# Attention layers: scheduling of the relative-position row moves into the query tiles on the sync queue

A Trainium2 kernel in raw Bass, reviewed for correctness before it was run.

## The reference

~~~python
import numpy as np
import jax
import jax.numpy as jnp
def _softmax(x, axis=-1):
    return jax.nn.softmax(x, axis=axis)
def _gelu(x):
    return jax.nn.gelu(x, approximate=True)
def _silu(x):
    return jax.nn.silu(x)
def _sigmoid(x):
    return jax.nn.sigmoid(x)
def _layernorm(x, axis=-1, eps=1e-05):
    m = jnp.mean(x, axis=axis, keepdims=True)
    v = jnp.var(x, axis=axis, keepdims=True)
    return (x - m) / jnp.sqrt(v + eps)
def _scatter_add(tgt, idx, src, axis=0):
    return tgt.at[idx].add(src)
def _segment_sum(src, seg, n):
    return jax.ops.segment_sum(src, seg, n)
kernel_name = 'mk_conv_preact_d4_conv_nhwc768_r4_c496a2'
def setup_inputs(seed: int=0):
    np.random.seed(seed)
    _w = jnp.asarray
    def _rec_inputs():
        import jax
        import jax.numpy as jnp
        _gk = jax.random.key(seed)
        x = 7.572e-06 + 1 * jax.random.normal(jax.random.fold_in(_gk, 1), (16, 14, 14, 192), jnp.float32)
        return x
    x = _rec_inputs()
    def _L0_conv_setup():
        import jax, jax.numpy as jnp
        import numpy as np
        B, H, W, C = (16, 14, 14, 192)
        key = jax.random.key(seed)
        k = jax.random.split(key, 5)
        s = 0.02
        return {'x': jax.random.normal(k[0], (B, H, W, C), dtype=jnp.float32), 'Wx': jax.random.normal(k[1], (3 * C, C), dtype=jnp.float32) * s, 'bx': jnp.zeros((3 * C,), dtype=jnp.float32), 'Wh': jax.random.normal(k[2], (3 * C, C), dtype=jnp.float32) * s, 'bh': jnp.zeros((3 * C,), dtype=jnp.float32), 'Wp': jax.random.normal(k[3], (C, C), dtype=jnp.float32) * s}
    _L0_conv_all = _L0_conv_setup()
    _L0_conv_in = {k: v for k, v in _L0_conv_all.items() if k in ('Wx', 'bx', 'Wh', 'bh', 'Wp')}
    del _L0_conv_all
    def _L1_conv_setup():
        import jax, jax.numpy as jnp
        import numpy as np
        NUM_HEADS = 12
        def _rel_table(size, rel_pos):
            coords = jnp.arange(size)[:, None] - jnp.arange(size)[None, :] + (size - 1)
            return rel_pos[coords]
        key = jax.random.key(seed)
        ks = jax.random.split(key, 7)
        B, H, W, C = (1, 16, 16, 192)
        hd = C // NUM_HEADS
        return {'x': jax.random.normal(ks[0], (B, H, W, C), dtype=jnp.float32), 'qkv_w': jax.random.normal(ks[1], (C, 3 * C), dtype=jnp.float32) * 0.02, 'qkv_b': jax.random.normal(ks[2], (3 * C,), dtype=jnp.float32) * 0.02, 'proj_w': jax.random.normal(ks[3], (C, C), dtype=jnp.float32) * 0.02, 'proj_b': jax.random.normal(ks[4], (C,), dtype=jnp.float32) * 0.02, 'rel_pos_h': jax.random.normal(ks[5], (2 * H - 1, hd), dtype=jnp.float32) * 0.02, 'rel_pos_w': jax.random.normal(ks[6], (2 * W - 1, hd), dtype=jnp.float32) * 0.02}
    _L1_conv_all = _L1_conv_setup()
    _L1_conv_in = {k: v for k, v in _L1_conv_all.items() if k in ('qkv_w', 'qkv_b', 'proj_w', 'proj_b', 'rel_pos_h', 'rel_pos_w')}
    del _L1_conv_all
    def _L2_conv_setup():
        import jax, jax.numpy as jnp
        import numpy as np
        N_EXPERTS = 8
        TOP_K = 2
        HIDDEN = 192
        INTER = 512
        def _gelu(h):
            return jax.nn.gelu(h, approximate=False)
        key = jax.random.key(seed)
        ks = jax.random.split(key, 12)
        s_in = 1.0 / np.sqrt(HIDDEN)
        s_mid = 1.0 / np.sqrt(INTER)
        return {'x': jax.random.normal(ks[0], (4, 16, 16, HIDDEN), dtype=jnp.float32), 'gate_w': jax.random.normal(ks[1], (N_EXPERTS, HIDDEN), dtype=jnp.float32), 'fc1_w': jax.random.uniform(ks[2], (N_EXPERTS, INTER, HIDDEN), jnp.float32, -s_in, s_in), 'fc1_b': jax.random.uniform(ks[3], (N_EXPERTS, INTER), jnp.float32, -s_in, s_in), 'fc2_w': jax.random.uniform(ks[4], (N_EXPERTS, HIDDEN, INTER), jnp.float32, -s_mid, s_mid), 'fc2_b': jax.random.uniform(ks[5], (N_EXPERTS, HIDDEN), jnp.float32, -s_mid, s_mid), 'w1_w': jax.random.uniform(ks[6], (INTER, HIDDEN), jnp.float32, -s_in, s_in), 'w1_b': jax.random.uniform(ks[7], (INTER,), jnp.float32, -s_in, s_in), 'w3_w': jax.random.uniform(ks[8], (INTER, HIDDEN), jnp.float32, -s_in, s_in), 'w3_b': jax.random.uniform(ks[9], (INTER,), jnp.float32, -s_in, s_in), 'w2_w': jax.random.uniform(ks[10], (HIDDEN, INTER), jnp.float32, -s_mid, s_mid), 'w2_b': jax.random.uniform(ks[11], (HIDDEN,), jnp.float32, -s_mid, s_mid)}
    _L2_conv_all = _L2_conv_setup()
    _L2_conv_in = {k: v for k, v in _L2_conv_all.items() if k in ('gate_w', 'fc1_w', 'fc1_b', 'fc2_w', 'fc2_b', 'w1_w', 'w1_b', 'w3_w', 'w3_b', 'w2_w', 'w2_b')}
    del _L2_conv_all
    def _L3_conv_setup():
        import jax, jax.numpy as jnp
        import numpy as np
        B, H, W, C, NH = (100, 14, 14, 192, 12)
        HD = C // NH
        def _get_rel_pos(q_size, k_size, rel_pos):
            coords = jnp.arange(q_size)[:, None] - jnp.arange(k_size)[None, :] + (k_size - 1)
            return rel_pos[coords]
        key = jax.random.key(seed)
        ks = jax.random.split(key, 6)
        s = 0.02
        return {'hidden_states': jax.random.normal(ks[0], (B, H, W, C), jnp.float32), 'qkv_w': jax.random.normal(ks[1], (3 * C, C), jnp.float32) * s, 'qkv_b': jnp.zeros((3 * C,), jnp.float32), 'proj_w': jax.random.normal(ks[2], (C, C), jnp.float32) * s, 'proj_b': jnp.zeros((C,), jnp.float32), 'rel_pos_h': jax.random.normal(ks[3], (2 * H - 1, HD), jnp.float32) * s, 'rel_pos_w': jax.random.normal(ks[4], (2 * W - 1, HD), jnp.float32) * s}
    _L3_conv_all = _L3_conv_setup()
    _L3_conv_in = {k: v for k, v in _L3_conv_all.items() if k in ('qkv_w', 'qkv_b', 'proj_w', 'proj_b', 'rel_pos_h', 'rel_pos_w')}
    del _L3_conv_all
    return {'x': x, 'L0_conv_Wx': _L0_conv_in['Wx'], 'L0_conv_bx': _L0_conv_in['bx'], 'L0_conv_Wh': _L0_conv_in['Wh'], 'L0_conv_bh': _L0_conv_in['bh'], 'L0_conv_Wp': _L0_conv_in['Wp'], 'L1_conv_qkv_w': _L1_conv_in['qkv_w'], 'L1_conv_qkv_b': _L1_conv_in['qkv_b'], 'L1_conv_proj_w': _L1_conv_in['proj_w'], 'L1_conv_proj_b': _L1_conv_in['proj_b'], 'L1_conv_rel_pos_h': _L1_conv_in['rel_pos_h'], 'L1_conv_rel_pos_w': _L1_conv_in['rel_pos_w'], 'L2_conv_gate_w': _L2_conv_in['gate_w'], 'L2_conv_fc1_w': _L2_conv_in['fc1_w'], 'L2_conv_fc1_b': _L2_conv_in['fc1_b'], 'L2_conv_fc2_w': _L2_conv_in['fc2_w'], 'L2_conv_fc2_b': _L2_conv_in['fc2_b'], 'L2_conv_w1_w': _L2_conv_in['w1_w'], 'L2_conv_w1_b': _L2_conv_in['w1_b'], 'L2_conv_w3_w': _L2_conv_in['w3_w'], 'L2_conv_w3_b': _L2_conv_in['w3_b'], 'L2_conv_w2_w': _L2_conv_in['w2_w'], 'L2_conv_w2_b': _L2_conv_in['w2_b'], 'L3_conv_qkv_w': _L3_conv_in['qkv_w'], 'L3_conv_qkv_b': _L3_conv_in['qkv_b'], 'L3_conv_proj_w': _L3_conv_in['proj_w'], 'L3_conv_proj_b': _L3_conv_in['proj_b'], 'L3_conv_rel_pos_h': _L3_conv_in['rel_pos_h'], 'L3_conv_rel_pos_w': _L3_conv_in['rel_pos_w']}
def reference(x, L0_conv_Wx, L0_conv_bx, L0_conv_Wh, L0_conv_bh, L0_conv_Wp, L1_conv_qkv_w, L1_conv_qkv_b, L1_conv_proj_w, L1_conv_proj_b, L1_conv_rel_pos_h, L1_conv_rel_pos_w, L2_conv_gate_w, L2_conv_fc1_w, L2_conv_fc1_b, L2_conv_fc2_w, L2_conv_fc2_b, L2_conv_w1_w, L2_conv_w1_b, L2_conv_w3_w, L2_conv_w3_b, L2_conv_w2_w, L2_conv_w2_b, L3_conv_qkv_w, L3_conv_qkv_b, L3_conv_proj_w, L3_conv_proj_b, L3_conv_rel_pos_h, L3_conv_rel_pos_w):
    import jax
    import jax.numpy as jnp
    def _L0_conv_ref(x, Wx, bx, Wh, bh, Wp):
        import jax, jax.numpy as jnp
        import numpy as np
        B, H, W, C = (16, 14, 14, 192)
        b, h_, w_, c = x.shape
        n = h_ * w_
        seq = x.reshape(b, n, c)
        x_zrn = jnp.einsum('bnc,dc->bnd', seq, Wx) + bx
        x_zrn_t = jnp.transpose(x_zrn, (1, 0, 2))
        def step(h, xz):
            h_zrn = h @ Wh.T + bh
            x_z, x_r, x_n = jnp.split(xz, 3, axis=-1)
            h_z, h_r, h_n = jnp.split(h_zrn, 3, axis=-1)
            z = jax.nn.sigmoid(x_z + h_z)
            r = jax.nn.sigmoid(x_r + h_r)
            ncand = jnp.tanh(x_n + r * h_n)
            h_new = (1.0 - z) * ncand + z * h
            return (h_new, h_new)
        h0 = jnp.zeros((b, c), dtype=x.dtype)
        _, hs = jax.lax.scan(step, h0, x_zrn_t)
        y = jnp.transpose(hs, (1, 0, 2))
        y = jnp.einsum('bnc,dc->bnd', y, Wp)
        return y.reshape(b, h_, w_, c)
    def _L1_conv_ref(x, qkv_w, qkv_b, proj_w, proj_b, rel_pos_h, rel_pos_w):
        import jax, jax.numpy as jnp
        import numpy as np
        NUM_HEADS = 12
        def _rel_table(size, rel_pos):
            coords = jnp.arange(size)[:, None] - jnp.arange(size)[None, :] + (size - 1)
            return rel_pos[coords]
        B, H, W, C = x.shape
        nh = NUM_HEADS
        hd = C // nh
        scale = hd ** (-0.5)
        N = H * W
        qkv = x.reshape(B, N, C) @ qkv_w + qkv_b
        qkv = qkv.reshape(B, N, 3, nh, hd).transpose(2, 0, 3, 1, 4).reshape(3, B * nh, N, hd)
        q, k, v = (qkv[0], qkv[1], qkv[2])
        attn = jnp.einsum('bqd,bkd->bqk', q * scale, k)
        Rh = _rel_table(H, rel_pos_h)
        Rw = _rel_table(W, rel_pos_w)
        qr = q.reshape(B * nh, H, W, hd)
        rel_h = jnp.einsum('bhwc,hkc->bhwk', qr, Rh)
        rel_w = jnp.einsum('bhwc,wkc->bhwk', qr, Rw)
        bias = rel_h[..., :, None] + rel_w[..., None, :]
        attn = attn + bias.reshape(B * nh, N, N)
        attn = jax.nn.softmax(attn, axis=-1)
        out = jnp.einsum('bqk,bkd->bqd', attn, v)
        out = out.reshape(B, nh, H, W, hd).transpose(0, 2, 3, 1, 4).reshape(B, H, W, C)
        return out @ proj_w + proj_b
    def _L2_conv_ref(x, gate_w, fc1_w, fc1_b, fc2_w, fc2_b, w1_w, w1_b, w3_w, w3_b, w2_w, w2_b):
        import jax, jax.numpy as jnp
        import numpy as np
        N_EXPERTS = 8
        TOP_K = 2
        HIDDEN = 192
        INTER = 512
        def _gelu(h):
            return jax.nn.gelu(h, approximate=False)
        B, H, W, C = x.shape
        xf = x.reshape(-1, C)
        scores = jax.nn.softmax(xf @ gate_w.T, axis=-1)
        top_v, top_i = jax.lax.top_k(scores, TOP_K)
        top_v = top_v / jnp.sum(top_v, axis=-1, keepdims=True)
        out = jnp.zeros_like(xf)
        for e in range(N_EXPERTS):
            w_e = jnp.sum(jnp.where(top_i == e, top_v, 0.0), axis=-1)
            h = _gelu(xf @ fc1_w[e].T + fc1_b[e])
            y = h @ fc2_w[e].T + fc2_b[e]
            out = out + w_e[:, None] * y
        shared = _gelu(xf @ w1_w.T + w1_b) * (xf @ w3_w.T + w3_b) @ w2_w.T + w2_b
        return (out + shared).reshape(B, H, W, C)
    def _L3_conv_ref(hidden_states, qkv_w, qkv_b, proj_w, proj_b, rel_pos_h, rel_pos_w):
        import jax, jax.numpy as jnp
        import numpy as np
        B, H, W, C, NH = (100, 14, 14, 192, 12)
        HD = C // NH
        def _get_rel_pos(q_size, k_size, rel_pos):
            coords = jnp.arange(q_size)[:, None] - jnp.arange(k_size)[None, :] + (k_size - 1)
            return rel_pos[coords]
        b, h, w, c = hidden_states.shape
        scale = HD ** (-0.5)
        qkv = hidden_states.reshape(b, h * w, c) @ qkv_w.T + qkv_b
        qkv = qkv.reshape(b, h * w, 3, NH, HD).transpose(2, 0, 3, 1, 4)
        q, k, v = (qkv[0], qkv[1], qkv[2])
        Rh = _get_rel_pos(h, h, rel_pos_h)
        Rw = _get_rel_pos(w, w, rel_pos_w)
        qr = q.reshape(b, NH, h, w, HD)
        rel_h = jnp.einsum('bnhwc,hkc->bnhwk', qr, Rh)
        rel_w = jnp.einsum('bnhwc,wkc->bnhwk', qr, Rw)
        bias = (rel_h[..., :, None] + rel_w[..., None, :]).reshape(b, NH, h * w, h * w)
        attn = jnp.einsum('bnqd,bnkd->bnqk', q, k) * scale + bias
        attn = jax.nn.softmax(attn, axis=-1)
        out = jnp.einsum('bnqk,bnkd->bnqd', attn, v)
        out = out.transpose(0, 2, 1, 3).reshape(b, h, w, c)
        return out @ proj_w.T + proj_b
    def _gn(v, G=32, eps=1e-05):
        B_, H_, W_, C_ = v.shape
        g = v.reshape(B_, H_, W_, G, C_ // G)
        m = jnp.mean(g, axis=(1, 2, 4), keepdims=True)
        s = jnp.var(g, axis=(1, 2, 4), keepdims=True)
        return ((g - m) / jnp.sqrt(s + eps)).reshape(v.shape)
    def _ln_c(v, eps=1e-06):
        m = jnp.mean(v, axis=-1, keepdims=True)
        s = jnp.var(v, axis=-1, keepdims=True)
        return (v - m) / jnp.sqrt(s + eps)
    def _ln_t(v, eps=1e-05):
        m = jnp.mean(v, axis=-1, keepdims=True)
        s = jnp.var(v, axis=-1, keepdims=True)
        return (v - m) / jnp.sqrt(s + eps)
    def _to_tokens(v):
        B_, H_, W_, C_ = v.shape
        return v.reshape(B_, H_ * W_, C_)
    def _from_tokens(t, like):
        return t.reshape(like.shape)
    x = x + _L0_conv_ref(_gn(x), L0_conv_Wx, L0_conv_bx, L0_conv_Wh, L0_conv_bh, L0_conv_Wp)
    x = x + _L1_conv_ref(_gn(x), L1_conv_qkv_w, L1_conv_qkv_b, L1_conv_proj_w, L1_conv_proj_b, L1_conv_rel_pos_h, L1_conv_rel_pos_w)
    x = x + _L2_conv_ref(_gn(x), L2_conv_gate_w, L2_conv_fc1_w, L2_conv_fc1_b, L2_conv_fc2_w, L2_conv_fc2_b, L2_conv_w1_w, L2_conv_w1_b, L2_conv_w3_w, L2_conv_w3_b, L2_conv_w2_w, L2_conv_w2_b)
    x = x + _L3_conv_ref(_gn(x), L3_conv_qkv_w, L3_conv_qkv_b, L3_conv_proj_w, L3_conv_proj_b, L3_conv_rel_pos_h, L3_conv_rel_pos_w)
    return x
_drawn_inputs = setup_inputs
def setup_inputs(seed=0):
    import zlib
    import numpy as np
    out = dict(_drawn_inputs(seed))
    spreads = {'L0_conv_bx': (0.0, 0.276),
     'L0_conv_bh': (0.0, 0.507),
     'L3_conv_qkv_b': (0.0, 0.309),
     'L3_conv_proj_b': (0.0, 0.1)}
    factors = {'L0_conv_Wh': 8.0,
     'L1_conv_qkv_w': 8.0,
     'L1_conv_qkv_b': 8.0,
     'L1_conv_proj_w': 6.111,
     'L1_conv_proj_b': 7.837,
     'L1_conv_rel_pos_h': 8.0,
     'L1_conv_rel_pos_w': 8.0,
     'L2_conv_fc1_b': 4.147,
     'L2_conv_w1_b': 6.812,
     'L2_conv_w3_b': 7.163,
     'L3_conv_qkv_w': 8.0,
     'L3_conv_rel_pos_h': 8.0,
     'L3_conv_rel_pos_w': 8.0,
     'L2_conv_fc2_b': 6.142,
     'L2_conv_w2_b': 5.867}
    for name, (base, spread) in spreads.items():
        noise = np.random.default_rng([zlib.crc32(name.encode()), seed]).standard_normal(out[name].shape)
        drawn = base * np.exp(spread * noise) if base else spread * noise
        out[name] = jnp.asarray(drawn.astype(out[name].dtype))
    for name, factor in factors.items():
        out[name] = (out[name] * factor).astype(out[name].dtype)
    return out
~~~

## The kernel before

This version passed the check below.

Parts that the change does not touch are left out, as marked.

~~~python
import numpy as np
import concourse.bass as bass
from concourse import mybir
from contextlib import ExitStack
f32, f32r = mybir.dt.float32, mybir.dt.float32r
bf16, fp16 = mybir.dt.bfloat16, mybir.dt.float16
ALU = mybir.AluOpType
ACT = mybir.ActivationFunctionType
AXIS = mybir.AxisListType
B, H, W, C = 16, 14, 14, 192
T = H * W
N = B * T
CP, CB = 96, 2
HEADS, HD = 12, 16
PAIRS = HEADS // 2
G, GC = 32, C // 32
E, F = 8, 512
FB = F // 128
TB = 2 * T
NT = N // TB
TH = T // 2
HSCALE = 2048.0
EPS = 1e-5
NEG = -3.0e38
class Scope:
# ... lines 26 to 35 left out
    def sb(self, name, shape, dt=f32):
        return self.stack.enter_context(self.nc.sbuf_tensor(f"{self.tag}_{name}", shape, dt))
    def ps(self, name, banks=1):
        return self.stack.enter_context(self.nc.psum_tensor(f"{self.tag}_{name}", [128, banks, 512], f32))
    def sem(self, name):
        self.sems.append(self.nc.alloc_semaphore(f"{self.tag}_{name}"))
        return self.sems[-1]
class GroupNorm:
    CHUNK = 4
# ... lines 45 to 96 left out
    def normalize(self, dve):
# ... lines 98 to 103 left out
        for b in range(B + 1):
# ... lines 105 to 110 left out
            if b >= 1:
                self.low(dve, b - 1, 0)
    def low(self, eng, b, k):
        cols = slice(b * T, (b + 1) * T)
        eng.wait_ge(self.xh_ready, CB * b + CB)
# ... lines 116 to 118 left out
    def gpsimd(self, pool):
# ... lines 120 to 124 left out
        for b in range(B):
            self.low(pool, b, 1)
    def tensor(self, pe, mean_sums, var_sums):
        pe.wait_ge(self.avg_in, 16)
# ... lines 129 to 132 left out
    def scalar(self, act, var_sums):
# ... lines 134 to 137 left out
        for b in range(B):
            for k in range(CB):
                cols = slice(b * T, (b + 1) * T)
                act.activation(self.xh[:CP, k, cols], self.x(k, cols), ACT.Identity, scale=self.rstd[:, k, b:b + 1],
                               bias=self.shift[:, k, b:b + 1]).then_inc(self.xh_ready, 1)
def split(eng, whole, high, low, high_ready, low_ready, count):
    eng.tensor_copy(high, whole).then_inc(high_ready, 1)
    eng.wait_ge(high_ready, count + 1)
    eng.tensor_tensor(low, whole, high.bitcast(f32), ALU.subtract).then_inc(low_ready, 1)
def product3(pe, out, wh, wl, xh, xl, start=True, stop=True, blocks=CB):
    terms = [(w, x, k) for k in range(blocks) for w, x in ((wh, xh), (wl, xh), (wh, xl))]
# ... lines 149 to 241 left out
def gru(nc, gates_in, cand_in, state, w, bhn, ident32):
    STEPS = 14
    with Scope(nc, "gru") as s:
# ... lines 245 to 253 left out
        KEPT_HIGH, KEPT_LOW, NEW_HIGH, NEW_LOW = range(4)
# ... lines 255 to 268 left out
        with nc.Block() as block:
# ... lines 270 to 335 left out
                        dve.tensor_tensor(hp[:, 1 - b, KEPT_LOW, :], kept[:, b, :], hp[:, 1 - b, KEPT_HIGH, :], ALU.subtract).then_inc(kept_low, 1)
                        dve.wait_ge(new_high, t + 2)
                        dve.wait_ge(new_ready, t + 1)
                        dve.tensor_tensor(hp[:, 1 - b, NEW_LOW, :], new[:, b, :], hp[:, 1 - b, NEW_HIGH, :], ALU.subtract).then_inc(new_low, 1)
                        dve.tensor_tensor(state[:, t + 1, :, :], two(new[:, b, :]), two(kept[:, b, :]), ALU.add).then_inc(h_ready, 1)
                        dve.wait_ge(h_ready, t + 2)
                        dve.tensor_scalar(two(half[:, 1 - b, :]), state[:, t + 1, :, :], 0.5, None, ALU.mult).then_inc(half_ready, 1)
            @block.tensor
            def _(pe):
                HIGH = [(0, 0), (1, 0), (2, 1)]
                LOW = [(0, 0), (2, 1)]
                def gate(out, g, b, part):
                    for m in range(2):
                        for wi, k in HIGH if part in (KEPT_HIGH, NEW_HIGH) else LOW:
                            last = pe.matmul(out[:, b, B * m:B * m + B], wp[:, wi, g, m, :], hp[:, b, part, B * k:B * k + B],
                                             start=False, stop=True, skip_group_check=True)
                    return last
                pe.wait_ge(most_ready, 1)
                pe.matmul(ps_r[0:1, 0, :128], most[:, :], ident32[:, :], start=True, stop=True).then_inc(most_turned, 1)
                pe.wait_ge(all_ready, 1)
                pe.matmul(ps_n[:, 0, 0:1], ones[:, :], most_all[:, :], start=True, stop=True).then_inc(spread, 1)
                pe.wait_ge(weights_ready, 1)
                with pe.Fori(0, T // STEPS) as it:
                    for u in range(STEPS):
                        t, b = it * STEPS + u, u % 2
                        for p in range(3):
                            pe.matmul(ps_r[:, b, :2 * B], ident[:, :], gates_in[:, t, p, 2:4, :], start=p == 0, stop=p == 2, skip_group_check=True)
                            pe.matmul(ps_n[:, b, :2 * B], ident[:, :], bp[:, p, :, :], start=p == 0, stop=p == 2, skip_group_check=True)
                            pe.matmul(ps_z[:, b, :2 * B], ident[:, :], gates_in[:, t, p, 0:2, :], start=p == 0, stop=p == 2, skip_group_check=True)
                        pe.wait_ge(kept_high, t + 1)
                        gate(ps_r, 1, b, KEPT_HIGH)
                        gate(ps_n, 2, b, KEPT_HIGH)
                        gate(ps_z, 0, b, KEPT_HIGH)
                        pe.wait_ge(new_high, t + 1)
                        gate(ps_r, 1, b, NEW_HIGH)
                        gate(ps_n, 2, b, NEW_HIGH)
                        pe.wait_ge(kept_low, t + 1)
                        gate(ps_r, 1, b, KEPT_LOW)
                        pe.wait_ge(new_low, t + 1)
                        gate(ps_r, 1, b, NEW_LOW).then_inc(r_summed, 1)
                        gate(ps_n, 2, b, KEPT_LOW)
                        gate(ps_n, 2, b, NEW_LOW).then_inc(n_summed, 1)
                        gate(ps_z, 0, b, NEW_HIGH)
                        gate(ps_z, 0, b, KEPT_LOW)
                        gate(ps_z, 0, b, NEW_LOW).then_inc(z_summed, 1)
            @block.scalar
            def _(act):
                with act.Fori(0, T // STEPS) as it:
                    for u in range(STEPS):
                        t, b = it * STEPS + u, u % 2
                        act.wait_ge(r_summed, t + 1)
                        act.activation(tr[:, b, :], ps_r[:, b, :2 * B], ACT.Tanh, scale=unscale[:, 0:1]).then_inc(tr_ready, 1)
                        act.wait_ge(z_summed, t + 1)
                        act.activation(tz[:, b, :], ps_z[:, b, :2 * B], ACT.Tanh, scale=unscale[:, 0:1]).then_inc(tz_ready, 1)
                        act.wait_ge(cand_ready, t + 1)
                        act.activation(tn[:, b, :], cand[:, b, :], ACT.Tanh).then_inc(tn_ready, 1)
def gru_out(nc, state, wp_dram, x_sb, x_dram):
    with Scope(nc, "go") as s:
        w = s.sb("w", [128, 2, CB, CP])
        ps = s.ps("ps", 4)
        loaded, summed, added, stored = s.sem("loaded"), s.sem("summed"), s.sem("added"), s.sem("stored")
        with nc.Block() as block:
            @block.sync
            def _(sp):
                sp.dma_start(w[:, 0, :, :], wp_dram[0:128]).then_inc(loaded, 16)
                sp.dma_start(w[0:64, 1, :, :], wp_dram[128:192]).then_inc(loaded, 16)
                for n in range(NT):
                    sp.wait_ge(added, 2 * n + 2)
                    sp.dma_start(x_dram[:, :, n * TB:(n + 1) * TB], x_sb[:, :, n * TB:(n + 1) * TB]).then_inc(stored, 16)
                sp.wait_ge(stored, 16 * NT)
            @block.tensor
            def _(pe):
                pe.wait_ge(loaded, 32)
                for n in range(NT):
                    for m in range(CB):
                        i = 2 * n + m
                        if i >= 4:
                            pe.wait_ge(added, i - 3)
                        for k, rows in ((0, 128), (1, 64)):
                            last = pe.matmul(ps[:CP, i % 4, :TB], w[:rows, k, m, :],
                                             state[:rows, 1:T + 1, k, 2 * n:2 * n + 2].rearrange("p t b -> p b t"),
                                             start=k == 0, stop=k == 1)
                        last.then_inc(summed, 1)
            @block.vector
            def _(dve):
                for n in range(NT):
                    for m in range(CB):
                        i = 2 * n + m
                        dve.wait_ge(summed, i + 1)
                        x = x_sb[:, m, n * TB:(n + 1) * TB]
                        dve.scalar_tensor_tensor(x, ps[:CP, i % 4, :TB], 1.0 / HSCALE, x, ALU.mult, ALU.add).then_inc(added, 1)
def gru_layer(nc, ins, x_in, y_out):
    with Scope(nc, "l0") as s:
        x_sb = s.sb("x", [CP, CB, N])
        with Scope(nc, "l0g") as s3:
            gates_in = s3.sb("gates_in", [128, T, 3, 4, B], bf16)
            cand_in = s3.sb("cand_in", [128, T, 2, B])
            wh, ident, bhn = s3.sb("wh", [128, CB, 3, 2, 128]), s3.sb("ident", [128, 128]), s3.sb("bhn", [128, 2])
            with Scope(nc, "l0n") as s2:
                xh, xl = s2.sb("xh", [CP, CB, N], f32r), s2.sb("xl", [CP, CB, N], f32r)
                gru_inputs(nc, x_in, ins["group_avg"], x_sb, xh, xl, ins["wx"], ins["bx"], ins["bh"], gates_in, cand_in,
                           [(wh[:, :, :, :, :], ins["wh"]), (ident[:, :], ins["ident128"]), (bhn[:, :], ins["bhn"])])
            with Scope(nc, "l0s") as s2:
                state = s2.sb("state", [128, T + 1, 2, B])
                gru(nc, gates_in, cand_in, state, wh, bhn, ident)
                gru_out(nc, state, ins["wp"], x_sb, y_out)
def attention(nc, tag, x_in, group_avg, xh, xl, v, wv_dram, bv_dram, w_dram, signs_dram, rel_dram, sel_dram, ident_dram, products, sums):
    ITEMS = NT + H
    ITEMS_OF_STEP = [0] + 4 * [1] + 9 * [2] + 2 * [0]
    LAG = 4
    EARLY = 12
    QK_MOVES, REL_MOVES = 12 * 16, 8 * 16
    with Scope(nc, tag) as s:
        qk = s.sb("qk", [128, N], f32r)
        q = [s.sb("q_a", [128, N], f32r), s.sb("q_b", [128, N], f32r)]
        k = [s.sb("k_a", [128, N], f32r), s.sb("k_b", [128, N], f32r)]
        rel = s.sb("rel", [128, N], f32r)
        vs = s.sb("vs", [128, 2 * B, 2, 33], f32r)
        w = s.sb("w", [CP + 1, PAIRS, CB, 128])
        wh, wl = s.sb("wh", [CP + 1, CB, 128], f32r), s.sb("wl", [CP + 1, CB, 128], f32r)
        wvh, wvl = s.sb("wvh", [CP, CB, C], f32r), s.sb("wvl", [CP, CB, C], f32r)
        signs = s.sb("signs", [128, 2])
        rh, rl = s.sb("rh", [128, H + W, 28], f32r), s.sb("rl", [128, H + W, 28], f32r)
        ident = s.sb("ident", [128, TH])
        hx = s.sb("hx", [128, 2, TB], f32r)
        mx = s.sb("mx", [128, 2, 4])
        mt = s.sb("mt", [128, 2, 64])
        p32, ph, pl = s.sb("p32", [128, 2, 2, TB]), s.sb("ph", [128, 4, 2, TB], f32r), s.sb("pl", [128, 2, 2, TB], f32r)
        o = s.sb("o", [33, 2, 2, TB])
        sel = s.sb("sel", [128, T])
        ps = s.ps("ps", 8)
        S_BANK, ITEM_BANK, T_BANK, O_BANK = 0, 2, 3, 7
        FIRST_BANKS, V_BANK = 4, 6
        def item_bank(p, n):
            return ITEM_BANK + n % FIRST_BANKS if isinstance(p, int) and p == 0 else ITEM_BANK
        norm = GroupNorm(s, lambda block, cols: q[block][:CP, cols].bitcast(f32), xh, xl, one_row=True,
                         place=v[:CP, :, :].rearrange("p i c -> p (i c)"))
        wv, bias_v = p32[:CP, 0, :, :C], p32[:TH, 1, 0, :C]
        mean_sums, var_sums = ps[:CP, 0, :CB * B], ps[:CP, 1, :CB * B]
        rw = rel[:, :(H + W) * 28].bitcast(f32).rearrange("p (n c) -> p n c", c=28)
        loaded, sel_in, const_ready, zeroed, q_zero = (s.sem(n) for n in ("loaded", "sel_in", "const_ready", "zeroed", "q_zero"))
        rh_ready, rl_ready, wh_ready, wl_ready = (s.sem(n) for n in ("rh_ready", "rl_ready", "wh_ready", "wl_ready"))
        vh_ready, vl_ready = s.sem("vh_ready"), s.sem("vl_ready")
        wv_in, wvh_ready, wvl_ready, v_summed, v_ready = (s.sem(n) for n in ("wv_in", "wvh_ready", "wvl_ready", "v_summed", "v_ready"))
        item_summed, item_high, item_low = s.sem("item_summed"), s.sem("item_high"), s.sem("item_low")
        qk_moved, rel_moved = ([s.sem(f"{n}_{half}_moved") for half in ("first", "second")] for n in ("qk", "rel"))
        s_summed, mx_ready, mh_ready, ml_ready = (s.sem(n) for n in ("s_summed", "mx_ready", "mh_ready", "ml_ready"))
        x_ready, x_copied, t_summed, p_ready = (s.sem(n) for n in ("x_ready", "x_copied", "t_summed", "p_ready"))
        pl_ready, o_summed, o_ready = (s.sem(n) for n in ("pl_ready", "o_summed", "o_ready"))
        o_free = [s.sem("even_free"), s.sem("odd_free")]
        def two(x):
            return x.rearrange("p (h k) -> p h k", h=2)
        def for_all_pairs(eng, step):
            for i in range(B):
                step(0, i, True, False)
            with eng.Fori(1, PAIRS - 1) as p:
                for i in range(B):
                    step(p, i, False, False)
            for i in range(B + LAG):
                step(PAIRS - 1, i, False, True)
        def image(p, i, lag, first):
            if i - lag >= B or (first and i < lag):
                return None
            return (p, i - lag) if i >= lag else (p - 1, i - lag + B)
        def behind(p, b, n):
            return b >= n or not isinstance(p, int) or p > 0
        def items_of_step(i):
            first = sum(ITEMS_OF_STEP[:i])
            return list(range(first, first + ITEMS_OF_STEP[i])) if i < B else []
        with nc.Block() as block:
            @block.sync
            def _(sp):
                qk_parts = [m for head in range(2) for m in (
                    (q[head], 64, k[head], 60, 2), (q[head], 0, qk, 64 * head, 32), (q[head], 80, qk, 64 * head, 16),
                    (k[head], 0, qk, 64 * head + 32, 16), (k[head], 16, qk, 64 * head + 32, 16), (k[head], 80, qk, 64 * head + 48, 16))]
                rel_parts = [m for head in range(2) for m in (
                    (q[head], 32, rel, 14 * head, 14), (q[head], 46, rel, 14 * head + 32, 14),
                    (q[head], 96, rel, 14 * head + 64, 14), (q[head], 110, rel, 14 * head + 96, 14))]
                def move(half, parts, moved):
                    cols = slice(half * N // 2, (half + 1) * N // 2)
                    for dst, at, src, first, rows in parts:
                        sp.dma_start(dst[at:at + rows, cols].bitcast(f32),
                                     src[first:first + rows, cols].bitcast(f32)).then_inc(moved[half], 16)
                sp.dma_start(sel[:, :], sel_dram).then_inc(sel_in, 16)
                norm.load(sp, x_in, group_avg)
                sp.dma_start(wv, wv_dram).then_inc(wv_in, 16)
                sp.dma_start(bias_v, bv_dram).then_inc(wv_in, 16)
                sp.dma_start(w[:, :, :, :], w_dram).then_inc(loaded, 16)
                sp.dma_start(rw, rel_dram).then_inc(loaded, 16)
                sp.dma_start(signs[:, :], signs_dram).then_inc(loaded, 16)
                sp.dma_start(ident[:TH, :], ident_dram).then_inc(loaded, 16)
                sp.wait_ge(const_ready, 2)
                sp.wait_ge(q_zero, 2)
                sp.wait_ge(item_low, NT)
                move(0, qk_parts, qk_moved)
                sp.wait_ge(item_low, ITEMS)
                move(0, rel_parts, rel_moved)
                move(1, qk_parts, qk_moved)
                move(1, rel_parts, rel_moved)
                def store(p, j):
                    sp.wait_ge(o_ready, p * B + 2 * j + 2)
                    cols = slice(j * TB, (j + 1) * TB)
                    pair = bass.ds(p * 2, 2)
                    sp.dma_start(products[pair, :, cols].rearrange("h r n -> r h n"), o[0:32, j % 2, :, :]).then_inc(o_free[j % 2], 16)
                    sp.dma_start(sums[pair, cols].rearrange("(a h) n -> a h n", a=1), o[32:33, j % 2, :, :]).then_inc(o_free[j % 2], 16)
                def step(p, i, first, last):
                    if i == 0 and not first:
                        sp.wait_ge(t_summed, p * B)
                        move(1, qk_parts, qk_moved)
                    if i == 2 and not first:
                        move(1, rel_parts, rel_moved)
                    now = image(p, i, LAG, first)
                    if now and now[1] % 2 == 1:
                        store(now[0], now[1] // 2)
                    if last:
                        return
                    if i == 9:
                        sp.wait_ge(t_summed, p * B + B // 2)
                    if i in (9, 11):
                        move(0, qk_parts[6 * (i // 11):6 * (i // 11) + 6], qk_moved)
                    if i == 13:
                        sp.wait_ge(item_low, ITEMS * (p + 1) + ITEMS)
                        move(0, rel_parts, rel_moved)
                for_all_pairs(sp, step)
                for slot in range(2):
                    sp.wait_ge(o_free[slot], 16 + PAIRS * 8 * B)
            @block.gpsimd
            def _(pool):
                def fill_k(head):
                    pool.tensor_copy(k[head][:, :].rearrange("p (b t) -> p b t", b=B),
                                     sel[:, :].rearrange("p (b t) -> p b t", b=1).to_broadcast([128, B, T])).then_inc(const_ready, 1)
                pool.memset(mt[:, :, :], 0.0).then_inc(zeroed, 1)
                pool.memset(vs[:, :, :, 32:33].bitcast(f32), 1.0).then_inc(zeroed, 1)
                pool.wait_ge(sel_in, 16)
                fill_k(0)
                pool.wait_ge(zeroed, 2)
                pool.wait_ge(const_ready, 1)
                norm.gpsimd(pool)
                fill_k(1)
                norm.await_images(pool, B)
                for head in range(2):
                    pool.memset(q[head][:, :].bitcast(f32), 0.0).then_inc(q_zero, 1)
                def step(p, i, first, last):
                    if i >= B:
                        return
                    g = p * B + i
                    pool.wait_ge(p_ready, 2 * g + 2)
                    if behind(p, i, 2):
                        pool.wait_ge(o_summed, g - 1)
                    pool.tensor_tensor(pl[:TH, i % 2, :, :], p32[:TH, i % 2, :, :], ph[:TH, i % 4, :, :].bitcast(f32),
                                       ALU.subtract).then_inc(pl_ready, 1)
                for_all_pairs(pool, step)
            @block.tensor
            def _(pe):
                def item(p, n):
                    if n == 0:
                        pe.wait_ge(wl_ready, p + 1)
                    bank = item_bank(p, n)
                    if not isinstance(p, int) or p or n == NT:
                        pe.wait_ge(item_low, ITEMS * p + n)
                    elif n >= FIRST_BANKS:
                        pe.wait_ge(item_low, n - FIRST_BANKS + 1)
                    if n < NT:
                        cols = slice(n * TB, (n + 1) * TB)
                        product3(pe, ps[:, bank, :TB], lambda c: wh[:, c, :], lambda c: wl[:, c, :],
                                 lambda c: xh[:, c, cols], lambda c: xl[:, c, cols]).then_inc(item_summed, 1)
                        return
                    q4 = qk[:, :].rearrange("p (b h w) -> p h w b", b=B, h=H)
                    for u in range(2):
                        r = 2 * (n - NT) + u
                        qs = q4[:, r, :, :].rearrange("p w b -> p b w") if r < H else q4[:, :, r - H, :].rearrange("p h b -> p b h")
                        out = ps[:28, bank, u * 224:u * 224 + 224]
                        pe.matmul(out, rh[:, r, :], qs, start=True, stop=False)
                        last = pe.matmul(out, rl[:, r, :], qs, start=False, stop=True)
                    last.then_inc(item_summed, 1)
                def logits_by_query(p, b):
                    if b % (B // 2) == 0:
                        pe.wait_ge(qk_moved[b // (B // 2)], QK_MOVES * (p + 1))
                        pe.wait_ge(rel_moved[b // (B // 2)], REL_MOVES * (p + 1))
                    if behind(p, b, 1):
                        pe.wait_ge(mx_ready, p * B + b)
                    keys = slice(b * T, (b + 1) * T)
                    for head in range(2):
                        for half in range(2):
                            queries = slice(b * T + half * TH, b * T + (half + 1) * TH)
                            last = pe.matmul(ps[:TH, S_BANK + head, half * T:half * T + T], q[head][:, queries],
                                             k[head][:, keys], start=True, stop=True)
                    last.then_inc(s_summed, 1)
                def maxima_to_rows(p, b):
                    pe.wait_ge(ml_ready, p * B + b + 1)
                    if behind(p, b, 1):
                        pe.wait_ge(x_copied, 2 * (p * B + b))
                    for half in range(2):
                        last = pe.matmul(ps[64:128, O_BANK, half * TH:half * TH + TH], mt[:TH, half, :], ident[:TH, :], start=True, stop=True)
                    last.then_inc(x_ready, 1)
                def logits_by_key(p, b):
                    pe.wait_ge(x_copied, 2 * (p * B + b) + 2)
                    if behind(p, b, 2):
                        pe.wait_ge(p_ready, 2 * (p * B + b) - 2)
                    queries = slice(b * T, (b + 1) * T)
                    for head in range(2):
                        for half in range(2):
                            keys = slice(b * T + half * TH, b * T + (half + 1) * TH)
                            last = pe.matmul(ps[:TH, T_BANK + 2 * (b % 2) + head, half * T:half * T + T], k[head][:, keys],
                                             q[head][:, queries], start=True, stop=True)
                    last.then_inc(t_summed, 1)
                def weigh_values(p, b):
                    pe.wait_ge(pl_ready, p * B + b + 1)
                    if b in (0, EARLY):
                        pe.wait_ge(vl_ready, 2 * p + (1 if b == 0 else 2))
                    if behind(p, b, 1):
                        pe.wait_ge(o_ready, p * B + b)
                    for head in range(2):
                        for half in range(2):
                            lhs = vs[:TH, 2 * b + half, head, :]
                            out = ps[:33, O_BANK, head * T:head * T + T]
                            pe.matmul(out, lhs, ph[:TH, b % 4, head, half * T:half * T + T], start=half == 0, stop=False)
                            last = pe.matmul(out, lhs, pl[:TH, b % 2, head, half * T:half * T + T], start=False, stop=half == 1)
                    last.then_inc(o_summed, 1)
                def step(p, i, first, last):
                    items = [] if last else items_of_step(i)
                    if i < B:
                        logits_by_query(p, i)
                    now = image(p, i, 1, first)
                    if now:
                        maxima_to_rows(*now)
                    for n in items[:1]:
                        item(p + 1, n)
                    before = image(p, i, LAG, first)
                    if before:
                        weigh_values(*before)
                    if now:
                        logits_by_key(*now)
                    for n in items[1:]:
                        item(p + 1, n)
                norm.tensor(pe, mean_sums, var_sums)
                pe.wait_ge(zeroed, 2)
                pe.wait_ge(rl_ready, 1)
                pe.wait_ge(wvl_ready, 1)
                pe.wait_ge(norm.row_ready, 2)
                for n in range(ITEMS):
                    if n < NT:
                        norm.await_images(pe, 2 * n + 2)
                    item(0, n)
                for i in range(2 * B):
                    if i >= 2:
                        pe.wait_ge(v_ready, i - 1)
                    tok = slice(i * TH, (i + 1) * TH)
                    product3(pe, ps[:TH, V_BANK + i % 2, :C], lambda c: xh[:CP, c, tok], lambda c: xl[:CP, c, tok],
                             lambda c: wvh[:, c, :], lambda c: wvl[:, c, :]).then_inc(v_summed, 1)
                pe.wait_ge(v_ready, 2 * B)
                pe.wait_ge(item_low, ITEMS)
                for_all_pairs(pe, step)
            @block.scalar
            def _(act):
                def item(p, n):
                    act.wait_ge(item_summed, ITEMS * p + n + 1)
                    if n < NT:
                        if isinstance(p, int) and p == 0 and n >= 2:
                            act.wait_ge(item_low, n - 1)
                        act.activation(hx[:, n % 2, :], ps[:, item_bank(p, n), :TB], ACT.Copy, scale=signs[:, 0:1]).then_inc(item_high, 1)
                        return
                    if n == NT and (not isinstance(p, int) or p):
                        for half in range(2):
                            act.wait_ge(rel_moved[half], REL_MOVES * p)
                    act.activation(rel_out(rel, n - NT, 0), rel_in(ps, item_bank(p, n)), ACT.Copy).then_inc(item_high, 1)
                def step(p, i, first, last):
                    items = [] if last else items_of_step(i)
                    now = image(p, i, 1, first)
                    if now:
                        pair, b = now
                        cols = slice(b * T, (b + 1) * T)
                        act.wait_ge(x_ready, pair * B + b + 1)
                        for head in range(2):
                            r = 64 + 32 * head
                            act.activation(q[head][64:66, cols], ps[r:r + 2, O_BANK, :T], ACT.Copy).then_inc(x_copied, 1)
                    for n in items[:1]:
                        item(p + 1, n)
                    now = image(p, i, 2, first)
                    if now:
                        pair, b = now
                        g = pair * B + b
                        act.wait_ge(t_summed, g + 1)
                        if behind(pair, b, 4):
                            act.wait_ge(o_summed, g - 3)
                        if behind(pair, b, 2):
                            act.wait_ge(pl_ready, g - 1)
                        banks = ps[:TH, T_BANK + 2 * (b % 2):T_BANK + 2 * (b % 2) + 2, :TB]
                        act.activation(ph[:TH, b % 4, :, :], banks, ACT.Exp).then_inc(p_ready, 1)
                        act.activation(p32[:TH, b % 2, :, :], banks, ACT.Exp).then_inc(p_ready, 1)
                    for n in items[1:]:
                        item(p + 1, n)
                norm.scalar(act, var_sums)
                act.wait_ge(loaded, 64)
                act.wait_ge(rl_ready, 1)
                for n in range(ITEMS):
                    item(0, n)
                for_all_pairs(act, step)
            @block.vector
            def _(dve):
# ... lines 736 to 740 left out
                def item(p, n):
                    dve.wait_ge(item_high, ITEMS * p + n + 1)
                    if n < NT:
                        if n % (NT // 2) == 0 and (not isinstance(p, int) or p):
                            dve.wait_ge(qk_moved[n // (NT // 2)], QK_MOVES * p)
                        dve.scalar_tensor_tensor(qk[:, n * TB:(n + 1) * TB], ps[:, item_bank(p, n), :TB], signs[:, 1:2],
                                                 hx[:, n % 2, :].bitcast(f32), ALU.mult, ALU.subtract).then_inc(item_low, 1)
                        return
                    dve.tensor_tensor(rel_out(rel, n - NT, 64), rel_in(ps, item_bank(p, n)), rel_out(rel, n - NT, 0).bitcast(f32),
                                      ALU.subtract).then_inc(item_low, 1)
                def step(p, i, first, last):
                    items = [] if last else items_of_step(i)
                    if i < B:
# ... lines 754 to 757 left out
                        m = mx[:TH, i % 2, :].rearrange("p (c h) -> p h c", c=2)
                        high, low = mt[:TH, :, 0:33:32], mt[:TH, :, 1:34:32]
                        dve.wait_ge(mx_ready, g + 1)
                        if behind(p, i, 1):
                            dve.wait_ge(x_ready, g)
                        dve.tensor_copy(high.bitcast(f32r), m).then_inc(mh_ready, 1)
                        dve.wait_ge(mh_ready, g + 1)
                        dve.tensor_tensor(low, m, high, ALU.subtract).then_inc(ml_ready, 1)
                    if i == 0 and not last:
                        split_w(p + 1)
# ... lines 768 to 798 left out
                norm.await_images(dve, B)
                for n in range(ITEMS):
                    item(0, n)
                for i in range(2 * B):
# ... lines 803 to 807 left out
def rel_in(ps, bank):
    return ps[:28, bank, :448].rearrange("p (u b w) -> p u b w", u=2, b=B)
def rel_out(rel, j, low):
    part = 0 if j < 7 else 32
    n = 2 * (j % 7)
    tile = rel[low + part:low + part + 28, :].rearrange("p (b h w) -> p h b w", b=B, h=H)
    return tile[:, n:n + 2, :, :] if j < 7 else tile.rearrange("p h b w -> p w b h")[:, n:n + 2, :, :]
def project(nc, tag, products, sums, w_dram, b_dram, x_dram, y_dram):
    KC = HEADS * 32 // 128
    SLOTS = 4
    with Scope(nc, tag) as s:
# ... lines 819 to 830 left out
        LOADS = 6
# ... lines 832 to 898 left out
def route(nc, x_in, group_avg, x_sb, xh, xl, packed, gate_dram, first_dram, ident_dram, w_rows, ahead):
    HALVES = 2 * B
# ... lines 901 to 1259 left out
def build(nc, ins, out, stop_after=99, only=None):
    scratch = {n: nc.dram_tensor(n, sh, f32, kind="Internal").ap() for n, sh in
# ... lines 1262 to 1270 left out
def selectors():
# ... lines 1272 to 1278 left out
    return sel, np.tile(signs, (2, 1))
def lay_out_attention(tag, wqkv, bqkv, wo, bo, rel_h, rel_w):
    o = {}
    rows = wqkv.reshape(C, 3, PAIRS, 2, HD)
    cols = [rows[:, part, :, head] for head in range(2) for part in (0, 0, 1, 1)]
    wqk = np.zeros((CP + 1, PAIRS, CB, 128), np.float32)
    wqk[:CP] = np.stack(cols, 2).reshape(CB, CP, PAIRS, 128).transpose(1, 2, 0, 3)
    b = bqkv.reshape(3, PAIRS, 2, HD)
    wqk[CP, :, 0] = np.stack([b[part, :, head] for head in range(2) for part in (0, 0, 1, 1)], 1).reshape(PAIRS, 128)
    o["_wqk"] = wqk
    o["_wv"] = np.ascontiguousarray(wqkv[:, 2 * C:].reshape(CB, CP, C).transpose(1, 0, 2))
    o["_bv"] = np.ascontiguousarray(np.broadcast_to(bqkv[2 * C:], (TH, C)))
    r = np.zeros((2, 4, HD, H + W, 2, H), np.float32)
    for n in range(H):
        for a, table in ((0, rel_h), (H, rel_w)):
            seen = table[n:n + H][::-1].T
            for head in range(2):
                r[head, 0:2, :, a + n, head, :] = seen
    o["_rel"] = r.reshape(128, H + W, 2 * H)
    w = wo.reshape(PAIRS // 2, 2, 2, 1, HD, C)
# ... lines 1299 to 1306 left out
def lay_out(i):
# ... lines 1308 to 1331 left out
    o["pick"] = np.ascontiguousarray(np.broadcast_to(np.tile(np.eye(E, dtype=np.float32), (1, 2))[:, :, None], (E, 2 * E, CP)))
# ... lines 1333 to 1339 left out
_BUILT_OUT = "out_0_dram"
def kernel(**inputs):
# ... lines 1342 to 1345 left out
    ins = {k[3:-5]: nc.dram_tensor(k, v.shape, mybir.dt.from_np(v.dtype), kind="ExternalInput").ap() for k, v in arrays.items()}
    out = nc.dram_tensor(_BUILT_OUT, [CP, CB, N], f32, kind="ExternalOutput").ap()
# ... lines 1348 to 1351 left out
~~~

## The change

The relative-position logits are built in two groups, seven items for the height table and then seven for the width table. The first-half moves into `q` used to wait for all of them and then went out together at step 13. This version splits the list into `rel_h_parts` and `rel_w_parts` and sends the height rows at step 11, as soon as their seven items are done. Fewer copies are then left between the last item of a pair and the first logits of the next one.

~~~diff
--- before.py
+++ after.py
@@ -507,11 +507,11 @@
             def _(sp):
                 qk_parts = [m for head in range(2) for m in (
                     (q[head], 64, k[head], 60, 2), (q[head], 0, qk, 64 * head, 32), (q[head], 80, qk, 64 * head, 16),
                     (k[head], 0, qk, 64 * head + 32, 16), (k[head], 16, qk, 64 * head + 32, 16), (k[head], 80, qk, 64 * head + 48, 16))]
-                rel_parts = [m for head in range(2) for m in (
-                    (q[head], 32, rel, 14 * head, 14), (q[head], 46, rel, 14 * head + 32, 14),
-                    (q[head], 96, rel, 14 * head + 64, 14), (q[head], 110, rel, 14 * head + 96, 14))]
+                rel_h_parts = [(q[head], 32 + low, rel, 14 * head + low, 14) for head in range(2) for low in (0, 64)]
+                rel_w_parts = [(q[head], 46 + low, rel, 14 * head + 32 + low, 14) for head in range(2) for low in (0, 64)]
+                rel_parts = rel_h_parts + rel_w_parts
                 def move(half, parts, moved):
                     cols = slice(half * N // 2, (half + 1) * N // 2)
                     for dst, at, src, first, rows in parts:
                         sp.dma_start(dst[at:at + rows, cols].bitcast(f32),
@@ -552,11 +552,14 @@
                     if i == 9:
                         sp.wait_ge(t_summed, p * B + B // 2)
                     if i in (9, 11):
                         move(0, qk_parts[6 * (i // 11):6 * (i // 11) + 6], qk_moved)
+                    if i == 11:
+                        sp.wait_ge(item_low, ITEMS * (p + 1) + NT + H // 2)
+                        move(0, rel_h_parts, rel_moved)
                     if i == 13:
                         sp.wait_ge(item_low, ITEMS * (p + 1) + ITEMS)
-                        move(0, rel_parts, rel_moved)
+                        move(0, rel_w_parts, rel_moved)
                 for_all_pairs(sp, step)
                 for slot in range(2):
                     sp.wait_ge(o_free[slot], 16 + PAIRS * 8 * B)
             @block.gpsimd
~~~

## The check

The check is the build for the chip, then a run in the instruction-level simulator with its race detector on. The run must end, and the outputs must be finite and agree with the reference within bounds. The ways it can end:

A. it passes
B. a data race: two accesses to the same memory (SBUF, PSUM or DRAM) that nothing orders, a PSUM bank conflict among them
C. a semaphore race: a wait that different increments can meet, or an increment or clear that is not ordered with a wait and can change what the wait sees
D. deadlock or hang: instructions wait on each other for ever, whether the build finds the cycle, the simulator stops, or the run times out
E. NaN or inf turns up in an output or on the way
F. wrong values: finite, but they differ from the reference by more than the check allows
G. a read of memory that was never written or still holds another tile's data, or an access out of bounds
H. the build refuses the kernel: no space, an operand or instruction that the hardware rules do not allow, or a check of the builder such as low-precision accumulation
I. the chip stops the program with an error

## The review, before the run

**Same rows moved.** The old list per head was (32 from 14·head), (46 from 14·head+32), (96 from 14·head+64) and (110 from 14·head+96). With `low` in (0, 64), `rel_h_parts` gives 32←14·head and 96←14·head+64. `rel_w_parts` gives 46←14·head+32 and 110←14·head+96. These are the same eight moves in another order. `rel_parts` is still their concatenation for the prologue and for half 1.

**Is the height data complete at the new wait?** This is the place that deserves the least trust. `NT` = 8, `H` = 14 and `ITEMS` = 22. Items 8..14 are j = 0..6, for which `rel_out` takes `part = 0` and writes rows 0..27 and 64..91. Each item writes two h values for every image, so j = 6 finishes h = 12 and 13. The wait `ITEMS * (p + 1) + NT + H // 2` asks for 15 items of pair p+1, which are items 0..14. The prologue accounts for pair 0's 22, so the base is right. Vector increments `item_low` in item order after waiting on `item_high`, so the wait covers both Scalar's high rows and Vector's low rows.

**Reads of `rel` beside the width items.** While the height copies run, items 15..21 write rows 32..59 and 96..123. The copies read rows 0..27 and 64..91. The columns interleave, but the partitions are disjoint.

**Overwriting `rel` for the following pair.** Scalar's item `NT` waits for both `rel_moved[half]` at `REL_MOVES * p`, and Vector follows it through `item_high`. Half 0 still gets 4 + 4 copies of 16 per pair, which is 128 = `REL_MOVES`. Every wait is on a multiple of the full total, so no wait relies on the order in which copies finish. This matters because the Trainium skill's page "DMA: Bandwidth & Descriptors" says DMAs from one issuing engine need not complete in order.

**Can early height increments meet an older wait?** The waits for 128·(p+1) are Tensor's at step 0 of pair p and Scalar's at item (p+1, 8) in step 7. The new copies follow `item_low` for item 14 and `t_summed` ≥ 16p+8, so both waits are already past.

**Overwriting `q` rows 32..45 and 96..109 in the first half.** The readers are `logits_by_query` and `logits_by_key` for images 0..7 of pair p. The last is `logits_by_key(p, 7)` in Tensor's step 8. SP has already waited for `t_summed` ≥ p·16+8 at i == 9, and the queue is in order. Later Tensor reads use second-half columns. Scalar's maxima go to rows 64..65.

**Deadlock.** Steps 1..4 run one item and steps 5..13 run two, so item 14 is the first item of step 10. At SP's step 11, `store(p, 3)` already waits for image 7's output, which Tensor makes in step 11, so the new wait holds SP no further back in the pipeline. Item 14 needs from SP the half-1 moves of steps 0 and 2 and the stores of earlier steps. Vector's output copy at step 10 or 12 needs slots stored at SP steps 7 or 9. SP owes nothing before its new wait that item 14 needs.

**Half 1 and loop edges.** `move(1, rel_parts, …)` at step 2 of the next pair still follows the step-13 wait for all 22 items. The `last` pass returns before the new block. The `first` pass uses p = 0 and waits for 22 + 15 = 37, which is reached.

**Build and numerics.** The wait expression has the form of existing ones such as `p * B + 2 * j + 2`. Copy shapes, dtypes and bitcasts are unchanged, and no tile, bank or semaphore is added. The values copied are identical, and no row is left unwritten before Tensor's wait for the full count.

Chances: A 94%, B 2%, C 1%, D 1%, E 0.3%, F 0.7%, G 0.3%, H 0.5%, I 0.2%.

Forecast: A

## The result

The version passed the check.

## Which parts matter

Each of these was run through the same check:

- the change without its part at lines 556 to 558 (from `if i == 13:`) of the kernel before: passed the check

## Why

**The height rows are finished before they are copied.** The new wait is `sp.wait_ge(item_low, ITEMS * (p + 1) + NT + H // 2)`. With `ITEMS` = 22, `NT` = 8 and `H` = 14, it asks for 15 items of pair p+1, numbers 0 to 14. `rel_out` puts j = 0..6 at `part = 0`, and j = 6 is item 14, which writes h = 12 and 13. Vector raises `item_low` only after waiting on `item_high`, so the count covers Scalar's rows as well as Vector's. A threshold one lower would no longer name item 14; the copies would then lean on the wait in `store(p, 3)`, which already implies 16 items as shown below, and not on this count (not run).

**Copies beside the width items.** Items 15 to 21 write rows 32..59 and 96..123 of `rel`, while the height copies read 0..27 and 64..91. The columns interleave, so only the partitions keep them apart. Sending `rel_w_parts` at step 11 under the same wait could read rows not yet finished (not run).

**Old rows of `q` are no longer needed.** The first-half columns hold images 0 to 7. Their last reader is `logits_by_key(p, 7)` in Tensor's step 8. `sp.wait_ge(t_summed, p * B + B // 2)` at `i == 9` stands earlier in SP's program, so it guards step 11 too.

**The totals still match.** Half 0 gets four copies at step 11 and four at step 13, that is 8 × 16 = 128 = `REL_MOVES` per pair. On `rel_moved`, Tensor and Scalar wait only for multiples of 128. When they wait on half 0, no copy past that value can have been issued, so completion order does not matter. That is what the Trainium skill's "DMA: Bandwidth & Descriptors" asks for, since DMAs of one engine need not finish in order. Leaving `move(0, rel_parts, rel_moved)` at step 13 beside the new step-11 move would give 12 copies, or 192, per pair. Pair 1's wait for 256 could then be met with four of the 320 counts' copies outstanding (not run).

**The new wait cannot stall the pipeline.** At step 11, SP first runs `store(p, 3)`, which waits for the output of image 7. Tensor makes that in step 11 with `weigh_values`, after `item(p + 1, 16)`. That item waits for `item_low` ≥ 22·(p+1) + 16, already above the new threshold of 22·(p+1) + 15. So by the time SP reaches the new wait, its condition holds.

**The run with a part left out.** The change without its part at lines 556 to 558 passed. Read as the whole second hunk, it leaves only the split and reordering of the list, with all eight copies at step 13. It shows that the new order of the list is harmless by itself, and that the early move is not needed for a correct result.

**Not settled.** No run shows a time, so whether the early copies shorten the change from one pair to the next is open. No run tested a lower threshold or the overlapping moves. Parts of Vector's step are left out, so the tie between `o_ready` and `o_summed` is taken from their use elsewhere.

## On a chip

The pass says nothing of whether four early copies save time on a chip, and no chip run is shown. The ordering rests on full-count semaphore waits in the code, which is the rule the Trainium skill's "DMA: Bandwidth & Descriptors" gives for copies that may finish out of order.

## The review in hindsight

The forecast was right. The deciding step was the count behind the new wait: it "asks for 15 items of pair p+1", worked out as items 0..14, with j = 6 finishing h = 12 and 13, and the remark that the width items touch only other partitions. The check that half 0 "still gets 4 + 4 copies of 16 per pair" closed the other likely slip, a total that no longer matches `REL_MOVES`.

The deadlock paragraph reached the right end by a longer road than needed. Beside `store(p, 3)`, it leaned on "Vector's output copy at step 10 or 12 needs slots stored at SP steps 7 or 9", which rests on lines left out above. The printed Tensor `step` gives a stronger argument: `item(p + 1, 16)` precedes `weigh_values` of image 7 in step 11, and its own wait already implies the new threshold. That is a gap in economy, not in the conclusion.

## What to carry to other kernels

When one batch of copies is split so that part goes out earlier, work out which producer item finishes the early part, and check that the new threshold counts through that item and that later writers touch other partitions or other columns, or wait for the copies. Add up the increments per trip again and confirm that every consumer waits for the total of all copies that can have been issued on that semaphore by then, or that any copies left out are issued only after the counted ones have completed, because DMAs from one engine need not complete in order. Check also that a wait orders the last reader of the destination before the new, earlier place in the program.
